# A change to a kernel

A Trainium2 kernel in raw Bass. Each change is traced through the code before it is run; then its result is given, and at the end why.

## The inputs

From the reference program:

~~~python
kernel_name = 'mk_early_fusion_embed_d1_tok_img256_r4_ea58ef'
~~~

The reference program's inputs, by name, type and shape:

~~~text
x: float32 [2, 64, 64, 64]
x_txt: int32 [2, 512]
fside_BS_continuous_positions: float32 [2, 512]
L0_tok_qkv_w: float32 [192, 64]
L0_tok_qkv_b: float32 [192]
L0_tok_proj_w: float32 [64, 64]
L0_tok_proj_b: float32 [64]
L0_txt_emb: float32 [64, 64]
L0_txt_locality_shapes: float32 [64, 4]
L0_txt_w1: float32 [128, 64, 7]
L0_txt_b1: float32 [128]
L0_txt_w2: float32 [64, 128, 5]
L0_txt_b2: float32 [64]
L0_txt_w3: float32 [1, 64, 3]
L0_txt_b3: float32 [1]
L0_txt_multiscale_widths: float32 [4]
L0_txt_scale_weights: float32 [4]
L0_attn_ln1_g: float32 [2, 64]
L0_attn_ln1_b: float32 [2, 64]
L0_attn_w_qkv: float32 [2, 64, 192]
L0_attn_w_out: float32 [2, 64, 64]
L0_attn_b_out: float32 [2, 64]
L0_attn_res_w: float32 [2, 8, 1, 33, 1]
L0_attn_ln2_g: float32 [2, 64]
L0_attn_ln2_b: float32 [2, 64]
L0_attn_w1: float32 [2, 64, 128]
L0_attn_b1: float32 [2, 128]
L0_attn_w2: float32 [2, 128, 64]
L0_attn_b2: float32 [2, 64]
L0_ffn_gate_w: float32 [64, 16]
L0_ffn_gate_b: float32 [16]
L0_ffn_w1: float32 [16, 64, 128]
L0_ffn_w2: float32 [16, 64, 128]
L0_ffn_w3: float32 [16, 128, 64]
~~~

## The kernel

This version passes the check below. Parts that the changes do not touch are left out, as marked.

~~~python
from contextlib import ExitStack
import numpy as np
import concourse.bass as bass
from concourse import mybir
F32 = mybir.dt.float32
F16 = mybir.dt.float16
I32 = mybir.dt.int32
ALU = mybir.AluOpType
ACT = mybir.ActivationFunctionType
AX = mybir.AxisListType
P = 128
B = 2
C = 64
NH = 8
HD = C // NH
IMG = 64
WIN = 8
NT_IMG = IMG * IMG // P
S_TXT = 512
NT = NT_IMG + S_TXT // P
N_TOK = NT * P
M = 64
GROUP = N_TOK // M
CHUNK = 512
NCH = N_TOK // CHUNK
TPC = CHUNK // P
NS = 4
ROUND = 1.5 * 2.0 ** 23
def pipelined(eng, n, stages):
# ... lines 30 to 60 left out
def wait_alone(eng, sem, value, passed):
    eng.wait_ge(sem, value)
    eng.sem_inc(passed, 1)
class Steps:
    def __init__(self, eng, sem):
        self.eng, self.sem, self.base, self.n = eng, sem, 0, 0
    def tick(self, ins):
        ins.then_inc(self.sem, 1)
        self.n += 1
    def hold(self):
        self.eng.wait_ge(self.sem, self.base + self.n)
    def enter(self, i, per):
        self.outer, self.per = (self.base, self.n), per
        self.base, self.n = self.base + self.n + i * per, 0
    def leave(self, turns):
# ... lines 76 to 82 stand in the diff
    HP = NH // 2
    sb = lambda n, s: ctx.enter_context(nc.sbuf_tensor(n, s, F32))
    x_in = sb("x_in", [P, 2, TPC, B, C])
# ... lines 86 to 98 stand in the diff
    s_ra = sem("rope_terms_ready")
    s_rd = sem("rope_done")
# ... lines 101 to 163 stand in the diff
    scores = sb("scores", [P, 4, NH * C])
    probs = sb("probs", [P, 4, NH * C])
    probsT = sb("probsT", [P, 4, NH * C])
    V1 = HD + 1
    v_diag = sb("v_diag", [P, 4, HP, B, 2, V1])
    row_max = sb("row_max", [P, 4, NH])
    row_inv = sb("row_inv", [P, 2, 2, NH])
    att = sb("att", [P, 2, 2, NH, HD])
    attT = sb("attT", [P, 2, P])
    proj = sb("proj", [P, NROW, WIN, C])
# ... lines 174 to 185 left out
    s_ptc = sem("window_probsT_copied")
    s_pv = sem("window_pv")
    s_iv = sem("window_inverse")
    s_at = sem("window_att")
    s_ot = sem("window_attT")
    s_otc = sem("window_attT_copied")
    s_pr = sem("window_projected")
    s_prc = sem("window_projected_copied")
    s_init = sem("window_init")
    s_out = sem("h_img_stored")
    turns = NW // 4
    pair = lambda i, lane: 2 * i + lane
    win = lambda i, lane, u: 4 * i + 2 * lane + u
    def window(t, i, lane, u):
        v = t[:, :, :].rearrange("p r (w n) -> p (r w) n", n=C).rearrange("p (i k) n -> p i k n", k=4)
        return v[:, i, 2 * lane + u].rearrange("p (a n) -> p a n", a=1)
    with nc.Block() as block:
        @block.gpsimd
        def _(pool):
            batches = W("batch_of").rearrange("p (b n) -> p b n", n=1).broadcast_to([P, B, C])
            heads = W("head_of").rearrange("p (h n) -> p h n", n=1).broadcast_to([P, NH, C])
            with pool.Fori(0, turns) as i:
                for lane in range(2):
                    for u in range(2):
                        k = 2 * lane + u
                        pool.wait_ge(s_opu, win(i, lane, u) + 1)
                        pool.tensor_tensor(q_diag[:, k], window(qT, i, lane, u).broadcast_to([P, B, C]), batches,
# ... lines 213 to 218 stand in the diff
            pe.sem_inc(s_vu, 2)
            pe.sem_inc(s_prc, 2)
            pe.wait_ge(s_init, 2)
            def product(i, lane):
                for u in range(2):
                    k = 2 * lane + u
# ... lines 225 to 234 left out
            def transposes(i, lane):
                for u in range(2):
                    k = 2 * lane + u
                    pe.wait_ge(s_e, win(i, lane, u) + 1)
                    for n in range(HP):
                        ins = pe.transpose(ps[:, k, n * P:(n + 1) * P], probs[:, k, n * P:(n + 1) * P], ident)
                    ins.then_inc(s_pt, 1)
            def outputs(i, lane):
                pe.wait_ge(s_vd, pair(i, lane) + 1)
                pe.wait_ge(s_prc, pair(i, lane) + 1)
# ... lines 245 to 252 left out
            def turned(i, lane):
                pe.wait_ge(s_at, pair(i, lane) + 1)
                pe.transpose(ps[:, 6 + lane, 3 * P:4 * P], att[:, lane].rearrange("p u h d -> p (u h d)"),
                             ident).then_inc(s_ot, 1)
# ... lines 257 to 262 left out
        def _(dve):
# ... lines 264 to 270 left out
            def softmax(i, lane):
                s3 = lambda k: ps[:, k, :].rearrange("p (h n) -> p h n", h=NH)
                for u in range(2):
                    dve.wait_ge(s_s, win(i, lane, u) + 1)
                    dve.sem_inc(s_opu, 1)
                    k = 2 * lane + u
                    dve.tensor_reduce(row_max[:, k], s3(k), AX.X, ALU.max).then_inc(s_mx, 1)
                for u in range(2):
# ... lines 279 to 281 left out
                    dve.tensor_tensor(scores[:, k].rearrange("p (h n) -> p h n", h=NH), s3(k), wide,
                                      ALU.subtract).then_inc(s_sub, 1)
            def values(i, lane):
                dve.wait_ge(s_v, pair(i, lane) + 1)
                dve.sem_inc(s_vu, 1)
                for u in range(2):
                    for hp in range(2):
                        rows = slice(hp * C, (hp + 1) * C)
                        src = ps[rows, 4 + lane, u * P:(u + 1) * P].rearrange("p (b n h d) -> p b n h d", b=B, n=HP, h=2)
                        ins = dve.tensor_tensor(
                            v_diag[rows, 2 * lane + u, :, :, hp, 0:HD].rearrange("p n b d -> p b n d"),
                            src[:, :, :, hp], bias_v[rows, :, :, hp], ALU.add)
                ins.then_inc(s_vd, 1)
            def normalise(i, lane):
                dve.wait_ge(s_pv, pair(i, lane) + 1)
                out = ps[:, 6 + lane, 0:2 * HP * 4 * V1].rearrange("p (n b h e) -> p n b h e", n=2 * HP, b=B, h=2)
                for b in range(B):
                    rows = slice(b * C, (b + 1) * C)
                    ins = dve.reciprocal(row_inv[rows, lane].rearrange("p u (n h) -> p (u n) h", h=2),
# ... lines 301 to 303 left out
                for b in range(B):
                    rows = slice(b * C, (b + 1) * C)
                    inv = row_inv[rows, lane].rearrange("p u (n h e) -> p (u n) h e", h=2, e=1)
                    ins = dve.tensor_tensor(att[rows, lane].rearrange("p u (n h) d -> p (u n) h d", h=2),
                                            out[rows, :, b, :, 0:HD], inv.broadcast_to([C, 2 * HP, 2, HD]), ALU.mult)
                ins.then_inc(s_at, 1)
            def projected(i, lane):
                dve.wait_ge(s_pr, pair(i, lane) + 1)
# ... lines 312 to 317 stand in the diff
            def twice(i, lane):
                for u in range(2):
                    k = 2 * lane + u
                    if u == 0:
                        act.wait_ge(s_vu, pair(i, lane) + 1)
                    act.activation(x_twice[:, k], window(xT, i, lane, u).broadcast_to([P, 2, C]),
                                   ACT.Copy).then_inc(s_xt, 1)
# ... lines 325 to 329 left out
            def probabilities(i, lane):
                for u in range(2):
                    k = 2 * lane + u
                    act.wait_ge(s_pt, win(i, lane, u) + 1)
                    act.activation(probsT[:, k], ps[:, k, :], ACT.Copy).then_inc(s_ptc, 1)
            def turned(i, lane):
# ... lines 336 to 352 stand in the diff
    E = C + 4
    TWO_PI = 6.283185
    K1, K2, K3 = 7, 5, 3
    sb = lambda n, s, d=F32: ctx.enter_context(nc.sbuf_tensor(n, s, d))
    W = lambda n: cols.view(wt, n)
    byte = sb("byte", [P, B, S_TXT], I32)
    pos = sb("pos", [P, B, S_TXT])
    PAIRS = (K1 + 1) // 2
# ... lines 361 to 364 left out
    gath = sb("gathered", [P, TILES, E])
# ... lines 366 to 390 left out
    s_a = sem("turns_shifted")
# ... lines 392 to 402 left out
    s_h = sem("text_h_ready")
    tile = lambda st, b: b * TT + st
    with nc.Block() as block:
        @block.sync
        def _(sp):
            sp.dma_start(byte[:, :, :], bytes_rep).then_inc(s_in, 16)
            sp.dma_start(pos[:, :, :], positions_rep).then_inc(s_in, 16)
        @block.vector
        def _(dve):
# ... lines 412 to 421 left out
            for half in range(2):
                dve.wait_ge(s_ga, half + 1)
                n = TILES // 2
                dve.tensor_copy(gath[:, half * n:(half + 1) * n], ps[:, 2 + half, 0:n * E].rearrange(
                    "p (t e) -> p t e", e=E)).then_inc(s_gc, 1)
# ... lines 427 to 439 left out
            def arguments(n):
# ... lines 441 to 451 left out
                dve.tensor_scalar(turns[:], z[:, b], phase[:, t:t + 1], None, ALU.add).then_inc(s_a, 1)
                dve.wait_ge(s_a, n + 1)
                dve.tensor_scalar(wave[:, st, b], turns[:], ROUND, ROUND, ALU.add,
                                  ALU.subtract).then_inc(s_d, 1)
                dve.wait_ge(s_d, n + 1)
                dve.tensor_tensor(wave[:, st, b], turns[:], wave[:, st, b], ALU.subtract).then_inc(s_r, 1)
# ... lines 458 to 486 left out
            ins.then_inc(s_h, 1)
        @block.tensor
        def _(pe):
# ... lines 490 to 496 left out
            w1 = W("conv1").rearrange("i (k o) -> i k o", k=PAIRS)
# ... lines 498 to 502 left out
            w2 = W("conv2").rearrange("i (k o) -> i k o", k=K2)
# ... lines 504 to 529 left out
        def _(act):
# ... lines 531 to 540 left out
            for b in range(B):
                act.wait_ge(s_c1, b + 1)
                act.activation(conv1[:, b, K2 // 2:K2 // 2 + S_TXT], ps[:, b, :], ACT.Gelu,
                               bias=W("bias1")).then_inc(s_g1, 1)
            square(0)
            for b in range(B):
                act.wait_ge(s_c2, b + 1)
                act.activation(conv2[:, b, K3 // 2:K3 // 2 + S_TXT], ps[0:C, 4 + b, :], ACT.Gelu,
                               bias=W("bias2")).then_inc(s_g2, 1)
# ... lines 550 to 563 left out
def text_columns(i):
    c = Columns()
    rep = lambda a: np.tile(np.asarray(a).reshape(1, -1), (P, 1))
    w1 = i["L0_txt_w1"].transpose(2, 1, 0)
    w1 = np.concatenate([w1, np.zeros_like(w1[:1])]).reshape(-1, 2 * C, w1.shape[2])
# ... lines 569 to 582 left out
class Norm:
# ... lines 584 to 586 left out
        sb = lambda n, s: ctx.enter_context(nc.sbuf_tensor(f"{name}_{n}", s, F32))
# ... lines 588 to 592 left out
        sem = lambda n: ctx.enter_context(nc.semaphore(f"{name}_{n}"))
        self.s_dve, self.s_c, self.s_sq, self.s_var, self.s_sd = map(sem, ("dve", "centred", "squared", "var", "dev"))
# ... lines 595 to 601 left out
    def run(self, src, turn):
        PT, n = self.PARTS, NT // self.PARTS * B
        small = lambda a, k: a[:, :, :].rearrange("p t b -> p (t b)")[:, k * n:(k + 1) * n]
        with self.nc.sbuf_tensor(f"norm_square_{next(self.names)}", [P, NT, B, C], F32) as square, \
# ... lines 606 to 631 left out
            def _(act):
                for k in range(PT):
                    act.wait_ge(self.s_c, PT * turn + k + 1)
                    act.activation(self.rows(square, k), self.rows(self.centred, k), ACT.Square).then_inc(self.s_sq, 1)
                for k in range(PT):
                    act.wait_ge(self.s_var, PT * turn + k + 1)
                    act.activation(small(self.rstd, k), small(self.rstd, k), ACT.Sqrt).then_inc(self.s_sd, 1)
class Layer:
    QK_PEAK = 2.0 ** 14
    HP = NH // 2
# ... lines 642 to 646 left out
        self.nc, self.ctx, self.ps, self.hh = nc, ctx, ps, hh
        self.W = lambda n: cols.view(weights, n)
        self.y = self.sb("y", [P, NT, B, C])
        self.scale = self.sb("qk_scale", [P, 2])
        self.unscale = self.sb("qk_unscale", [P, 1])
        self.sems = {}
    def sb(self, n, s, ctx=None, dtype=F32):
        return (ctx or self.ctx).enter_context(self.nc.sbuf_tensor(n, s, dtype))
    def sem(self, name):
        if name not in self.sems:
            self.sems[name] = self.ctx.enter_context(self.nc.semaphore(name))
        return self.sems[name]
# ... lines 659 to 672 left out
def later(i):
    return not (isinstance(i, int) and i == 0)
def first_norm(nc, ctx, norm, y, turn):
    s_y = ctx.enter_context(nc.semaphore("y_ready"))
    with nc.Block() as block:
        @block.vector
        def _(dve):
            with dve.Fori(0, NCH // Layer.U) as i:
                for u in range(Layer.U):
                    normed(dve, norm, chunk_of(y, i, u), i, u).then_inc(s_y, 1)
            dve.wait_ge(s_y, NCH)
def project_values(L, turn, norm, xnT, V, V_padded):
    nc, ps, W = L.nc, L.ps, L.W
    sem = L.sem
    s_n, s_t, s_xT = (sem("normed_" + n) for n in ("ready", "transposed", "xT_ready"))
    s_xu, s_v, s_vc = (sem("norm1_" + n) for n in ("xT_copied", "values", "values_copied"))
    s_most, s_all = sem("scale_most"), sem("lm_all_max")
# ... lines 690 to 692 left out
    with ExitStack() as stage:
# ... lines 694 to 697 left out
        with nc.Block() as block:
# ... lines 699 to 735 left out
                def transposes(i, lane):
                    pe.wait_ge(s_n, at_n(i, lane) + 1)
                    if later(i):
                        pe.wait_ge(s_xT, at_n(i, lane) - 1)
                    for t in range(TPH):
                        ins = pe.transpose(ps[:, lane, t * P:(t + 1) * P], xn[:, lane, t].rearrange("p b c -> p (b c)"),
                                           W("ident"))
                    ins.then_inc(s_t, 1)
# ... lines 744 to 753 left out
            def _(act):
                def turned(i, lane):
                    act.wait_ge(s_t, at_n(i, lane) + 1)
                    if later(i):
                        act.wait_ge(s_v, at(i, lane) - 1)
                        act.wait_ge(s_xu, at(i, lane) - 1)
                    act.activation(xs[:, lane], ps[:, lane, 0:HALF], ACT.Identity, bias=W("ln1_b"),
                                   scale=W("ln1_g")).then_inc(s_xT, 1)
                pipelined(act, NU, [(0, turned)])
            @block.gpsimd
            def _(pool):
                wait_alone(pool, s_most, turn + 1, sem("waits_passed"))
                pool.partition_all_reduce(bound[:], most[:, 0:2], P, bass.bass_isa.ReduceOp.max).then_inc(s_all, 1)
                def kept(i, lane):
                    wait_alone(pool, s_xT, at_n(i, lane) + 1, sem("waits_passed"))
                    out = xnT[:, :].rearrange("p (i k n) -> p i k n", k=2, n=HALF)[:, i, lane]
                    pool.tensor_copy(out, xs[:, lane]).then_inc(s_xu, 1)
                pipelined(pool, NU, [(0, kept)])
def landmarks(L, turn, xnT, q12, k12, X_diag, XT_diag, Z, ZT, ZT_diag):
    nc, ps, W, sem = L.nc, L.ps, L.W, L.sem
    G = B * NH
    SCALE = float(HD) ** -0.5
    STEPS, BEFORE_EXP = 26, 13
    s_s, s_pr, s_b, s_at, s_e, s_tr, s_mx, s_ar, s_m2, s_wd, s_p1 = (sem("lm_" + n) for n in (
        "dve", "projected", "diag", "scores", "exp", "transposed", "max", "all_max", "inputs", "by_head", "part1"))
    with ExitStack() as stage:
# ... lines 780 to 783 left out
        X = L.sb("X", [P, NH, M], stage)
# ... lines 785 to 790 left out
        inv = L.sb("lm_inv", [P, 1], stage)
        rows = lambda b: slice(b * M, (b + 1) * M)
        with nc.Block() as block:
            @block.vector
            def _(dve):
# ... lines 796 to 841 left out
                st.tick(dve.tensor_reduce(sm[:, 1], XT_diag[:].rearrange("p h b m -> p h (b m)"), AX.X, ALU.add,
                                          apply_absolute_value=True))
# ... lines 844 to 872 left out
            def _(act):
                act.wait_ge(s_s, turn * STEPS + BEFORE_EXP)
                act.activation(X[:], X[:], ACT.Exp).then_inc(s_e, 1)
                for k, parts in enumerate((q12, k12)):
                    act.wait_ge(s_wd, 2 * turn + k + 1)
                    act.activation(parts[:, 0], wide_qk[:, k], ACT.Copy).then_inc(s_p1, 1)
# ... lines 879 to 907 left out
def landmark_values(L, turn, xnT, V, q12, O, XT_diag, Z, ZT, ZT_diag):
    nc, ps, W, sem = L.nc, L.ps, L.W, L.sem
    HP, VP, ITERS = L.HP, L.VP, L.ITERS
# ... lines 911 to 922 left out
    with ExitStack() as stage:
        kT = L.sb("lv_kT", [P, B, CHUNK], stage, F16)
# ... lines 925 to 944 left out
        rows = lambda b: slice(b * M, (b + 1) * M)
# ... lines 946 to 952 left out
        with nc.Block() as block:
            @block.tensor
            def _(pe):
                def keys(c, b):
                    if not (isinstance(c, int) and c == 0 and b == 0):
                        pe.wait_ge(s_k2, k_of(c, b))
                    chunk = xnT[:, :].rearrange("p (c n) -> p c n", n=CHUNK)[:, c]
# ... lines 960 to 975 left out
                def transposes(c, s):
                    hf = s % 2
                    for k in range(2):
                        pe.wait_ge(s_e, 2 * u_of(c, s) + k + 1)
                        for t in range(TPC):
                            ins = pe.transpose(ps[:, 2 * hf + k, t * P:(t + 1) * P],
                                               pr[:, hf, k, t * P:(t + 1) * P], W("ident"))
                        ins.then_inc(s_t, 1)
# ... lines 984 to 1027 left out
            def _(dve):
# ... lines 1029 to 1048 left out
                def sums(c, s):
# ... lines 1050 to 1088 left out
            def _(act):
# ... lines 1090 to 1107 left out
                def scaled(out, count):
# ... lines 1109 to 1124 left out
            def _(pool):
                batches = W("batch_of").rearrange("p (h b m) -> p h b m", h=1, m=1).broadcast_to([P, NH, B, M])
                twice = lambda a: a.rearrange("p h (n m) -> p h n m", n=1).broadcast_to([P, NH, B, M])
                with pool.Fori(0, ITERS) as i:
                    wait_alone(pool, s_c, c_of(i) + 3, sem("waits_passed"))
                    pool.tensor_tensor(T_diag[:], twice(T[:, 0]), batches, ALU.mult).then_inc(s_td2, 1)
                    wait_alone(pool, s_z, z_of(i) + 2, sem("waits_passed"))
                    pool.tensor_tensor(ZT_diag[:], twice(ZT[:]), batches, ALU.mult).then_inc(s_zd, 1)
def landmark_weights(L, turn, O, ZT_diag, w_diag):
    nc, ps, W, sem = L.nc, L.ps, L.W, L.sem
    HP, V1, G = L.HP, L.V1, B * L.HP
    s_i, s_p, s_d = (sem("lw_" + n) for n in ("init", "product", "diag"))
    with ExitStack() as stage:
        inv = L.sb("lw_inv", [P, G], stage)
# ... lines 1139 to 1167 left out
            def _(pe):
                wait_alone(pe, s_i, 10 * turn + 10, L.sem("waits_passed"))
                for h in range(NH):
                    ins = pe.matmul(ps[:, 0, h * HD:(h + 1) * HD], ZT_diag[:, h].rearrange("p b m -> p (b m)"),
                                    O0[:, h // 2, h % 2], start=True, stop=True)
                ins.then_inc(s_p, 1)
def value_convolution(L, turn, V, res):
    nc, ps, W, sem = L.nc, L.ps, L.W, L.sem
# ... lines 1176 to 1178 left out
    before = W("band_before").rearrange("p (h n) -> p h n", h=NH)
    after = W("band_after").rearrange("p (h n) -> p h n", h=NH)
# ... lines 1181 to 1200 left out
        def _(dve):
            copy(dve, dve.tensor_copy, 0)
def attend(L, turn, xnT, k12, w_diag, res, y):
    nc, ps, W, sem = L.nc, L.ps, L.W, L.sem
    HP, V1 = L.HP, L.V1
    s_qp, s_qc, s_s, s_mx, s_sub, s_e, s_t, s_tc, s_pv, s_iv, s_a, s_ar, s_ot, s_otc, s_pr, s_y, s_b = (
# ... lines 1207 to 1210 left out
    with ExitStack() as stage:
        qT = L.sb("at_qT", [P, 2, B, P], stage, F16)
# ... lines 1213 to 1216 left out
        inv = L.sb("at_inv", [P, 2, B * NH], stage)
# ... lines 1218 to 1222 left out
        with nc.Block() as block:
            @block.tensor
            def _(pe):
# ... lines 1226 to 1239 left out
                def transposes(i, lane):
                    for b in range(B):
                        k = 2 * lane + b
                        pe.wait_ge(s_e, n(i, lane, b) + 1)
                        for p in range(HP):
                            ins = pe.transpose(ps[:, k, p * P:(p + 1) * P], sc[:, k, p * P:(p + 1) * P], W("ident"))
                        ins.then_inc(s_t, 1)
# ... lines 1247 to 1254 left out
                def turned(i, lane):
                    pe.wait_ge(s_ar, m(i, lane) + 1)
                    ahead = min(3, NT - 1 - 2 * i - lane) if isinstance(i, int) else 3
                    pe.wait_ge(s_q2, m(i, lane) + ahead + 1)
                    pe.transpose(ps[:, 6 + lane, 2 * P:3 * P], o[:, lane].rearrange("p b h d -> p (b h d)"),
                                 W("ident")).then_inc(s_ot, 1)
# ... lines 1261 to 1303 left out
            def _(pool):
                wide = W("b_out").rearrange("p (t b c) -> p t b c", t=1, b=1).broadcast_to([P, TPC, B, C])
                with pool.Fori(0, NCH) as c:
                    rows = y[:, :, :, :].rearrange("p (c t) b e -> p c t b e", t=TPC)[:, c]
                    pool.tensor_tensor(rows, rows, wide, ALU.add).then_inc(s_b, 1)
            @block.scalar
            def _(act):
# ... lines 1311 to 1316 left out
                def exponentials(i, lane):
                    for b in range(B):
                        k = 2 * lane + b
                        act.wait_ge(s_sub, n(i, lane, b) + 1)
                        act.activation(sc[:, k], sc[:, k], ACT.Exp, scale=L.unscale[:]).then_inc(s_e, 1)
                def probabilities(i, lane):
                    for b in range(B):
                        k = 2 * lane + b
                        act.wait_ge(s_t, n(i, lane, b) + 1)
                        act.activation(prT[:, k], ps[:, k, :].rearrange("p (h n) -> p h n", n=P),
                                       ACT.Copy).then_inc(s_tc, 1)
                def turned(i, lane):
                    act.wait_ge(s_ot, m(i, lane) + 1)
                    act.activation(oT[:, lane], ps[:, 6 + lane, 2 * P:3 * P], ACT.Copy).then_inc(s_otc, 1)
                pipelined(act, NT, [(3, probabilities), (4, turned), (2, exponentials), (0, queries)])
def feed_forward(L, turn, norm, y):
    nc, ps, W, sem = L.nc, L.ps, L.W, L.sem
    s_n, s_t, s_x = (sem("normed_" + n) for n in ("ready", "transposed", "xT_ready"))
    s_h, s_g, s_o, s_b, s_y = (sem("ff_" + n) for n in ("hidden", "gelu", "out", "bias_added", "y"))
# ... lines 1336 to 1338 left out
    with ExitStack() as stage:
# ... lines 1340 to 1343 left out
        with nc.Block() as block:
            @block.gpsimd
            def _(pool):
                wide = W("b2").rearrange("p (t b c) -> p t b c", t=1, b=1).broadcast_to([P, TPH, B, C])
                def bias(i, lane):
                    pool.tensor_tensor(half_of(y, i, lane), half_of(y, i, lane), wide, ALU.add).then_inc(s_b, 1)
                pipelined(pool, NU, [(0, bias)])
            @block.vector
            def _(dve):
# ... lines 1353 to 1356 left out
                def add(i, lane):
                    dve.wait_ge(s_o, at(i, lane) + 1)
                    dve.wait_ge(s_b, at(i, lane) + 1)
# ... lines 1360 to 1363 left out
            def _(pe):
                def transposes(i, lane):
                    pe.wait_ge(s_n, at_n(i, lane) + 1)
                    if later(i):
                        pe.wait_ge(s_x, at_n(i, lane) - 1)
                    for t in range(TPH):
                        ins = pe.transpose(ps[:, lane, t * P:(t + 1) * P], xn[:, lane, t].rearrange("p b c -> p (b c)"),
                                           W("ident"))
                    ins.then_inc(s_t, 1)
                def hidden(i, lane):
                    pe.wait_ge(s_x, at_n(i, lane) + 1)
# ... lines 1375 to 1379 left out
                    ins.then_inc(s_h, 1)
# ... lines 1381 to 1391 left out
            def _(act):
                def turned(i, lane):
                    act.wait_ge(s_t, at_n(i, lane) + 1)
                    if later(i):
                        act.wait_ge(s_h, at(i, lane) - 1)
                    act.activation(xs[:, lane], ps[:, lane, 0:HALF], ACT.Identity, bias=W("ln2_b"),
                                   scale=W("ln2_g")).then_inc(s_x, 1)
                def gelu(i, lane):
                    act.wait_ge(s_h, at(i, lane) + 1)
                    if later(i):
                        act.wait_ge(s_o, at(i, lane) - 1)
                    act.activation(hd[:, lane].rearrange("p b n -> p (b n)"), ps[:, 2 + lane, :], ACT.Gelu,
                                   bias=W("b1")).then_inc(s_g, 1)
                act.activation(unused[:], W("b1"), ACT.Gelu)
                pipelined(act, NU, [(2, gelu), (1, turned)])
def attention_layer(L, turn, norm, weights, w_att, s_l):
    with L.nc.Block() as block:
        @block.sync
        def _(sp):
            sp.dma_start(weights[:], w_att[turn]).then_inc(s_l, 16)
    y, HP = L.y, L.HP
    with ExitStack() as stage:
        norm.run(y, 1 + 2 * turn)
        with L.nc.Block() as block:
            @block.sync
            def _(sp):
                wait_alone(sp, s_l, 16 * turn + 16, L.sem("waits_passed"))
# ... lines 1419 to 1437 left out
NE = 16
HID = 128
TOP = 2
class Experts:
    X_SCALE = 2.0 ** 10
    W_PEAK = 2.0 ** 10
    QUARTERS = 4
    def __init__(self, nc, ctx):
        self.nc = nc
        sb = lambda n, s, d=F16: ctx.enter_context(nc.sbuf_tensor("moe_" + n, s, d))
        self.w_a = sb("w_part1", [P, NE, 2 * HID])
        self.w_b = sb("w_part2", [P, NE, 2 * HID])
        self.down = sb("down", [P, NE, C], F32)
        self.unscale = sb("unscale", [P, 1], F32)
        self.s_load, self.s_dve, self.s_all, self.s_w, self.s_a, self.s_b = (
            ctx.enter_context(nc.semaphore("moe_" + n)) for n in (
                "weights_loaded", "dve", "peak_of_all", "w_scaled", "w_part1", "w_part2"))
    def place(self, ctx):
        sb = lambda n, s: ctx.enter_context(self.nc.sbuf_tensor("moe_" + n, s, F32))
        self.raw = sb("raw", [P, NE, 2 * HID])
        self.scaled = sb("scaled", [P, NE, 2 * HID])
        self.peak = sb("peak", [P, 1])
        self.all = sb("peak_of_all", [P, 1])
        self.inv = sb("scale", [P, 1])
    def load(self, sp, w1, w2, w3):
        for half in range(2):
            for k, w in enumerate((w1, w2)):
# ... lines 1465 to 1504 stand in the diff
        "ready", "transposed", "xT_ready", "part1", "part2", "logits", "logits_copied"))
    s_d, s_e = sem("dve"), sem("exp")
    with ExitStack() as stage:
        sb = lambda n, s, d=F32: stage.enter_context(nc.sbuf_tensor("rt_" + n, s, d))
        xn = sb("xn", [P, B, TPC, 2, C])
        xs = sb("xs", [P, B, CHUNK])
        x1 = sb("x_part1", [P, B, CHUNK], F16)
# ... lines 1512 to 1517 left out
        later = lambda c: not (isinstance(c, int) and c == 0)
        cols = lambda t, c, b, rows: t[rows, b].rearrange("p (c n) -> p c n", n=CHUNK)[:, c]
        lower, upper = slice(0, C), slice(C, P)
        with nc.Block() as block:
            @block.vector
            def _(dve):
                def normalise(c, b):
                    if later(c):
                        dve.wait_ge(s_t, u_of(c, b) - 1)
                    r = norm.rstd[:, :, :].rearrange("p (c t) (b n) -> p c t b n", t=TPC, n=1)[:, c, :, b]
                    x = norm.centred[:, :, :, :].rearrange("p (c t) b n -> p c t b n", t=TPC)[:, c, :, b]
                    for n in range(2):
                        ins = dve.tensor_tensor(xn[:, b, :, n], x, r.broadcast_to([P, TPC, C]), ALU.mult)
                    ins.then_inc(s_n, 1)
                def part2(c, b):
                    dve.wait_ge(s_x, u_of(c, b) + 1)
                    dve.wait_ge(s_1, u_of(c, b) + 1)
                    dve.scalar_tensor_tensor(cols(x12, c, b, upper), xs[upper, b], Experts.X_SCALE, x1[upper, b],
                                             ALU.mult, ALU.subtract).then_inc(s_2, 1)
                def logits(c, b):
                    dve.wait_ge(s_l, u_of(c, b) + 1)
                    out = prob[:, :, :].rearrange("p (c t b) e -> p c t b e", t=TPC, b=B)[:, c, :, b]
                    bias = W("gate_b").rearrange("p (t e) -> p t e", t=1).broadcast_to([P, TPC, NE])
                    dve.tensor_tensor(out, ps[:, 2 + b, 0:TPC * NE].rearrange("p (t e) -> p t e", t=TPC), bias,
# ... lines 1542 to 1572 left out
            def _(pe):
                def transposes(c, b):
                    pe.wait_ge(s_n, u_of(c, b) + 1)
                    if later(c):
                        pe.wait_ge(s_1, u_of(c, b) - 1)
                    for t in range(TPC):
                        ins = pe.transpose(ps[:, b, t * P:(t + 1) * P], xn[:, b, t].rearrange("p n c -> p (n c)"),
                                           W("ident"))
                    ins.then_inc(s_t, 1)
                def logits(c, b):
                    pe.wait_ge(s_x, u_of(c, b) + 1)
# ... lines 1584 to 1591 left out
            def _(act):
                def part1(c, b):
# ... lines 1594 to 1597 left out
                    act.activation(xs[:, b], ps[:, b, :], ACT.Copy).then_inc(s_x, 1)
                    act.activation(cols(x12, c, b, lower), ps[lower, b, :], ACT.Copy, scale=Experts.X_SCALE)
                    act.activation(x1[upper, b], ps[upper, b, :], ACT.Copy, scale=Experts.X_SCALE).then_inc(s_1, 1)
# ... lines 1601 to 1603 left out
def experts(nc, ctx, ps, E, x12, gate, hh, out, s_o):
    sem = lambda n: ctx.enter_context(nc.semaphore("moe_" + n))
    s_h1, s_h2, s_sl, s_hd, s_z, s_gu, s_acc = map(sem, (
        "h1", "h2", "silu", "hidden", "out", "out_used", "summed"))
    sb = lambda n, s: ctx.enter_context(nc.sbuf_tensor("moe_" + n, s, F32))
# ... lines 1609 to 1634 left out
    with nc.Block() as block:
        @block.tensor
        def _(pe):
            def hidden(e, c, b):
                cols = lambda t: t[:, b].rearrange("p (c n) -> p c n", n=CHUNK)[:, c]
                for k, done in enumerate((s_h1, s_h2)):
# ... lines 1641 to 1643 left out
                    pe.matmul(out, w(E.w_b), cols(x12), start=False, stop=True).then_inc(done, 1)
# ... lines 1645 to 1653 left out
        def _(act):
            act.activation(unused[:], E.down[:, 0, 0:1], ACT.Silu)
            with act.Fori(0, NE) as e:
                with act.Fori(0, NCH) as c:
                    for b in range(B):
                        act.wait_ge(s_h1, unit(e, c, b) + 1)
                        act.activation(silu[:, b], ps[:, b, :], ACT.Silu, scale=E.unscale[:]).then_inc(s_sl, 1)
        @block.vector
        def _(dve):
            dve.sem_inc(s_gu, 2)
# ... lines 1664 to 1668 left out
            def weigh(e, c, b):
# ... lines 1670 to 1672 left out
                dve.tensor_tensor(gated[:, b], ps[:, 4 + b, 0:TPC * C].rearrange("p (t n) -> p t n", n=C),
                                  gt.broadcast_to([P, TPC, C]), ALU.mult).then_inc(s_gu, 1)
            in_order(dve, multiply, weigh)
        @block.gpsimd
        def _(pool):
            pool.sem_inc(s_acc, 2)
            with pool.Fori(0, NE) as e:
                with pool.Fori(0, NCH) as c:
                    for b in range(B):
                        pool.wait_ge(s_gu, unit(e, c, b) + 3)
                        pool.wait_ge(s_acc, unit(e, c, b) + 2)
                        rows = hh[:, :, :, :].rearrange("p (c t) b n -> p c b t n", t=TPC)[:, c, b]
                        pool.tensor_tensor(rows, rows, gated[:, b], ALU.add).then_inc(s_acc, 1)
            pool.wait_ge(s_acc, unit(NE, 0, 0) + 2)
        @block.sync
        def _(sp):
            with sp.Fori(0, NCH) as c:
                for b in range(B):
                    sp.wait_ge(s_acc, unit(NE - 1, c, b) + 3)
                    rows = hh[:, :, :, :].rearrange("p (c t) b n -> p c b t n", t=TPC)[:, c, b]
                    sp.dma_start(out[b].rearrange("(c t p) n -> p c t n", p=P, t=TPC)[:, c], rows).then_inc(s_o, 16)
            sp.wait_ge(s_o, 16 * B * NCH)
# ... lines 1695 to 1734 left out
    near, before, after = (banded(s).transpose(1, 0, 2) for s in (0, -P, P))
# ... lines 1736 to 1738 left out
def build(nc, x, bytes_rep, positions_rep, w_img, w_txt, w_att, w_moe, w1, w2, w3, h_img, out, cols):
    with ExitStack() as ctx:
        ps = ctx.enter_context(nc.psum_tensor("ps", [P, 8, 512], F32))
        hh = ctx.enter_context(nc.sbuf_tensor("hh", [P, NT, B, C], F32))
        sem = lambda n: ctx.enter_context(nc.semaphore(n))
        s_w = sem("weights_loaded")
        s_h = sem("h_loaded")
        def load(stage, name, src, n, wait=True):
            tile = stage.enter_context(nc.sbuf_tensor(name, list(src.shape), F32))
            with nc.Block() as block:
                @block.sync
                def _(sp):
                    sp.dma_start(tile[:], src).then_inc(s_w, 16)
                    if wait:
                        sp.wait_ge(s_w, 16 * n)
            return tile
        with ExitStack() as stage:
            wt = load(stage, "weights_txt", w_txt, 1)
            text_field(nc, stage, sem, ps, bytes_rep, positions_rep, wt, cols["txt"], hh)
        E = Experts(nc, ctx)
# ... lines 1759 to 1773 stand in the diff
        with ExitStack() as stage:
            weights = stage.enter_context(nc.sbuf_tensor("weights_att", [P, cols["att"].width], F32))
            L = Layer(nc, stage, ps, hh, weights, cols["att"])
            first_norm(nc, stage, norm, L.y, 0)
            with nc.Block() as block:
                @block.gpsimd
                def _(pool):
                    for name in ("pinv_copied", "pinv_diag"):
                        pool.sem_inc(L.sem(name), 1)
            with nc.Fori(0, 2) as turn:
                attention_layer(L, turn, norm, weights, w_att, s_l)
            with nc.Block() as block:
# ... lines 1786 to 1792 stand in the diff
            with nc.Block() as block:
                @block.sync
                def _(sp):
                    sp.wait_ge(s_w, 16 * 3)
            x12 = stage.enter_context(nc.sbuf_tensor("x_parts", [P, B, N_TOK], F16))
            gate = stage.enter_context(nc.sbuf_tensor("gate", [P, NT, B, NE], F32))
            route(nc, stage, ps, norm, x12, gate, lambda n: cols["moe"].view(wm, n))
            experts(nc, stage, ps, E, x12, gate, hh, out, sem("out_stored"))
# ... lines 1801 to 1803 left out
def image_columns(i):
    c = Columns()
    w, bias = i["L0_tok_qkv_w"], i["L0_tok_qkv_b"]
    pair = np.arange(C) ^ 1
    wq, wk, wv = w[0:C], w[C:2 * C], w[2 * C:3 * C]
    bq, bk, bv = bias[0:C], bias[C:2 * C], bias[2 * C:3 * C]
    all_rows = (0, P)
    c.add("ident", all_rows, np.eye(P, dtype=np.float32))
    for name, m in (("wq", wq), ("wq_pair", wq[pair]), ("wk", wk), ("wk_pair", wk[pair]), ("wv", wv)):
        c.add(name, all_rows, both(m.T))
    c.add("bias", all_rows, np.stack([np.tile(m, B) for m in (bq, bq[pair], bk, bk[pair])], 1))
# ... lines 1815 to 1820 left out
    y, xx = np.divmod(np.arange(WIN * WIN), WIN)
# ... lines 1822 to 1824 left out
    c.add("cos", all_rows, np.tile(np.cos(ang), (B, 1)))
    c.add("sin", all_rows, np.tile(np.sin(ang) * sign, (B, 1)))
# ... lines 1827 to 1829 left out
def kernel(**inputs):
# ... lines 1831 to 1834 left out
    cols = {"img": image_columns(i), "txt": text_columns(i), "att": layers[0], "moe": moe_columns(i)}
# ... lines 1836 to 1847 left out
    h_img = nc.dram_tensor("h_img", (B, IMG * IMG, C), F32, kind="Internal").ap()
# ... lines 1849 to 1852 left out
~~~

## The check

Each version is built for the chip and then run in the instruction-level simulator with its race detector on. The run must end, and the outputs must be finite and agree with the reference within bounds. A version can fail by a data race, a semaphore race, a deadlock, NaN or inf, wrong values, a read of memory that it has not written, or a refusal by the build. The simulator fills memory that was never written with NaN and refuses most reads of bytes that still belong to an earlier tile.

## Change 1, to the kernel above

~~~diff
--- before.py
+++ after.py
@@ -76,7 +76,7 @@
         assert self.n == self.per, (self.n, self.per)
         base, n = self.outer
         self.base, self.n = base, n + turns * self.per
-def image_attention(nc, ctx, sem, ps, x, wa, cols, h_img, load_more):
+def image_attention(nc, ctx, sem, ps, x, wa, cols, h_img, hh, s_h, weights_loaded, load_more, finish):
     NROW = IMG // WIN
     NW = NROW * WIN
     SCALE = float(HD) ** -0.5
@@ -86,13 +86,12 @@
     xT = sb("xT", [P, NROW, CHUNK])
     qT = sb("qT", [P, NROW, CHUNK])
     kT = sb("kT", [P, NROW, CHUNK])
-    rope_a = sb("rope_a", [P, 2, CHUNK])
-    rope_b = sb("rope_b", [P, 2, CHUNK])
+    rope_a = sb("rope_a", [P, 2, 2, CHUNK])
+    rope_b = sb("rope_b", [P, 2, 2, CHUNK])
     W = lambda n: cols.view(wa, n)
     ident = W("ident")
     over_windows = lambda n: W(n).rearrange("p (w n) -> p w n", w=1).broadcast_to([P, WIN, WIN * WIN])
     s_x = [sem("x_loaded_0"), sem("x_loaded_1")]
-    s_xu = sem("x_used")
     s_tr = sem("x_transposed")
     s_xT = sem("xT_ready")
     s_qk = sem("qk_projected")
@@ -101,63 +100,65 @@
     with nc.Block() as block:
         @block.sync
         def _(sp):
-            with sp.Fori(0, NROW // 2) as i:
-                for u in range(2):
-                    sp.wait_ge(s_xu, 2 * i + u + 1)
-                    for b in range(B):
-                        rows = x[b].rearrange("(i u t y) x c -> i u (y x) t c", u=2, t=TPC, y=2)
-                        sp.dma_start(x_in[:, u, :, b, :], rows[i, u]).then_inc(s_x[u], 16)
+            def fetch(i, u):
+                if later(i):
+                    sp.wait_ge(s_tr, 2 * i + u - 1)
+                for b in range(B):
+                    rows = x[b].rearrange("(i u t y) x c -> i u (y x) t c", u=2, t=TPC, y=2)
+                    sp.dma_start(x_in[:, u, :, b, :], rows[i, u]).then_inc(s_x[u], 16)
+            pipelined(sp, NROW, [(0, fetch)])
+            load_more(sp)
         @block.tensor
         def _(pe):
-            pe.sem_inc(s_xu, 2)
-            pe.sem_inc(s_ra, 4)
-            with pe.Fori(0, NROW // 2) as i:
-                for u in range(2):
-                    pe.wait_ge(s_x[u], 32 * i + 32)
-                    for t in range(TPC):
-                        ins = pe.transpose(ps[:, 0, t * P:(t + 1) * P],
-                                           x_in[:, u, t].rearrange("p b c -> p (b c)"), ident)
-                    ins.then_inc(s_tr, 1)
-                    pe.wait_ge(s_tr, 2 * i + u + 1)
-                    pe.sem_inc(s_xu, 1)
-                    pe.wait_ge(s_xT, 2 * i + u + 1)
-                    pe.wait_ge(s_ra, 4 * (2 * i + u) + 4)
-                    chunk = xT[:, :, :].rearrange("p (i u) n -> p i u n", u=2)[:, i, u]
-                    for n, name in enumerate(("wq", "wq_pair", "wk", "wk_pair")):
-                        pe.matmul(ps[:, 1 + n, :], W(name), chunk, start=True, stop=True).then_inc(s_qk, 1)
+            weights_loaded(pe)
+            def transposes(i, u):
+                pe.wait_ge(s_x[u], 32 * i + 32)
+                if later(i):
+                    pe.wait_ge(s_xT, 2 * i + u - 1)
+                for t in range(TPC):
+                    ins = pe.transpose(ps[:, (0, 5)[u], t * P:(t + 1) * P],
+                                       x_in[:, u, t].rearrange("p b c -> p (b c)"), ident)
+                ins.then_inc(s_tr, 1)
+            def projections(i, u):
+                pe.wait_ge(s_xT, 2 * i + u + 1)
+                chunk = xT[:, :, :].rearrange("p (i u) n -> p i u n", u=2)[:, i, u]
+                for n, name in enumerate(("wq", "wq_pair", "wk", "wk_pair")):
+                    if later(i) or u:
+                        pe.wait_ge(s_ra, 4 * (2 * i + u) - 3 + n)
+                    pe.matmul(ps[:, 1 + n, :], W(name), chunk, start=True, stop=True).then_inc(s_qk, 1)
+            pipelined(pe, NROW, [(0, transposes), (1, projections)])
         @block.scalar
         def _(act):
-            with act.Fori(0, NROW // 2) as i:
-                for u in range(2):
-                    act.wait_ge(s_tr, 2 * i + u + 1)
-                    out = xT[:, :, :].rearrange("p (i u) (w y x) -> p i u y w x", u=2, y=WIN, x=WIN)[:, i, u]
-                    for y in range(WIN):
-                        ins = act.activation(out[:, y], ps[:, 0, y * IMG:(y + 1) * IMG].rearrange(
-                            "p (w x) -> p w x", x=WIN), ACT.Copy)
-                    ins.then_inc(s_xT, 1)
+            def turned(i, u):
+                act.wait_ge(s_tr, 2 * i + u + 1)
+                out = xT[:, :, :].rearrange("p (i u) (w y x) -> p i u y w x", u=2, y=WIN, x=WIN)[:, i, u]
+                for y in range(WIN):
+                    ins = act.activation(out[:, y], ps[:, (0, 5)[u], y * IMG:(y + 1) * IMG].rearrange(
+                        "p (w x) -> p w x", x=WIN), ACT.Copy)
+                ins.then_inc(s_xT, 1)
+            pipelined(act, NROW, [(0, turned)])
         @block.vector
         def _(dve):
-            dve.sem_inc(s_rd, 1)
-            with dve.Fori(0, NROW // 2) as i:
-                for u in range(2):
-                    for n in range(4):
-                        dve.wait_ge(s_qk, 4 * (2 * i + u) + n + 1)
-                        if n == 0:
-                            dve.wait_ge(s_rd, 2 * i + u + 1)
-                        out = (rope_a, rope_b)[n % 2][:, n // 2, :].rearrange("p (w n) -> p w n", w=WIN)
-                        dve.scalar_tensor_tensor(
-                            out=out, in0=ps[:, 1 + n, :].rearrange("p (w n) -> p w n", w=WIN),
-                            scalar=W("bias")[:, n:n + 1], in1=over_windows(("cos", "sin")[n % 2]),
-                            op0=ALU.add, op1=ALU.mult).then_inc(s_ra, 1)
+            def rotated(i, u):
+                if later(i):
+                    dve.wait_ge(s_rd, 2 * i + u - 1)
+                for n in range(4):
+                    dve.wait_ge(s_qk, 4 * (2 * i + u) + n + 1)
+                    out = (rope_a, rope_b)[n % 2][:, u, n // 2, :].rearrange("p (w n) -> p w n", w=WIN)
+                    dve.scalar_tensor_tensor(
+                        out=out, in0=ps[:, 1 + n, :].rearrange("p (w n) -> p w n", w=WIN),
+                        scalar=W("bias")[:, n:n + 1], in1=over_windows(("cos", "sin")[n % 2]),
+                        op0=ALU.add, op1=ALU.mult).then_inc(s_ra, 1)
+            pipelined(dve, NROW, [(0, rotated)])
         @block.gpsimd
         def _(pool):
-            with pool.Fori(0, NROW // 2) as i:
-                for u in range(2):
-                    pool.wait_ge(s_ra, 4 * (2 * i + u) + 8)
-                    for n, dst in enumerate((qT, kT)):
-                        out = dst[:, :, :].rearrange("p (i u) n -> p i u n", u=2)[:, i, u]
-                        ins = pool.tensor_tensor(out, rope_a[:, n], rope_b[:, n], ALU.add)
-                    ins.then_inc(s_rd, 1)
+            def sums(i, u):
+                pool.wait_ge(s_ra, 4 * (2 * i + u) + 4)
+                for n, dst in enumerate((qT, kT)):
+                    out = dst[:, :, :].rearrange("p (i u) n -> p i u n", u=2)[:, i, u]
+                    ins = pool.tensor_tensor(out, rope_a[:, u, n], rope_b[:, u, n], ALU.add)
+                ins.then_inc(s_rd, 1)
+            pipelined(pool, NROW, [(0, sums)])
     q_diag = sb("q_diag", [P, 4, B, C])
     k_diag = sb("k_diag", [P, 4, NH, C])
     x_twice = sb("x_twice", [P, 4, 2, C])
@@ -213,6 +214,7 @@
                                            ALU.mult)
                         pool.tensor_tensor(k_diag[:, k], window(kT, i, lane, u).broadcast_to([P, NH, C]), heads,
                                            ALU.mult).then_inc(s_op, 1)
+            finish["gpsimd"](pool)
         @block.tensor
         def _(pe):
             pe.sem_inc(s_opu, 4)
@@ -312,6 +314,7 @@
                 dst = proj[:, :, :, :].rearrange("p r w c -> p (r w c)").rearrange("p (i k n) -> p i k n", k=2, n=2 * C)
                 dve.tensor_tensor(dst[:, i, lane], ps[:, 6 + lane, 0:P], W("bias_proj"), ALU.add).then_inc(s_prc, 1)
             pipelined(dve, 2 * turns, [(0, softmax), (1, normalise), (0, values), (2, projected)])
+            finish["vector"](dve)
         @block.scalar
         def _(act):
             act.activation(warm[:], ident[:, 0:1], ACT.Exp)
@@ -336,17 +339,27 @@
                 act.wait_ge(s_ot, pair(i, lane) + 1)
                 act.activation(attT[:, lane], ps[:, 6 + lane, 3 * P:4 * P], ACT.Copy).then_inc(s_otc, 1)
             pipelined(act, 2 * turns, [(1, probabilities), (0, twice), (2, turned), (0, exponentials)])
+            finish["scalar"](act)
         @block.sync
         def _(sp):
-            load_more(sp)
-            with sp.Fori(0, NROW) as r:
+            def store(r):
                 sp.wait_ge(s_prc, (r + 1) * (WIN // 2) + 2)
                 for b in range(B):
                     dst = h_img[b].rearrange("(r y w x) c -> r y x w c", r=NROW, y=WIN, w=WIN)
                     for y in range(WIN):
                         p0 = b * C + y * WIN
                         sp.dma_start(dst[r, y], proj[p0:p0 + WIN, r]).then_inc(s_out, 16)
-            sp.wait_ge(s_out, 16 * B * WIN * NROW)
+            def reload(r):
+                sp.wait_ge(s_out, 16 * B * WIN * (r + 1))
+                for b in range(B):
+                    rows = hh[:, 0:NT_IMG, b, :].rearrange("p (r t) c -> p r t c", r=NROW)[:, r]
+                    sp.dma_start(rows, h_img[b].rearrange("(r t p) c -> p r t c", p=P, r=NROW)[:, r]).then_inc(s_h, 16)
+            store(0)
+            with sp.Fori(0, NROW - 1) as r:
+                store(r + 1)
+                reload(r)
+            reload(NROW - 1)
+            sp.wait_ge(s_h, 16 * B * NROW)
 def text_field(nc, ctx, sem, ps, bytes_rep, positions_rep, wt, cols, hh):
     TT = S_TXT // P
     TILES = B * TT
@@ -1465,40 +1478,35 @@
                 sp.dma_start(self.raw[half * C:(half + 1) * C, :, k * HID:(k + 1) * HID],
                              w.rearrange("e c h -> c e h")).then_inc(self.s_load, 16)
         sp.dma_start(self.down[:], w3.rearrange("e h c -> h e c")).then_inc(self.s_load, 16)
-    def split(self, block):
+    def quarters(self, t):
         n = NE // self.QUARTERS
-        part = lambda t, q: t[:, q * n:(q + 1) * n, :]
-        @block.vector
-        def _(dve):
-            dve.wait_ge(self.s_load, 16 * 5)
-            dve.tensor_reduce(self.peak[:], self.raw[:].rearrange("p e h -> p (e h)"), AX.X, ALU.max,
-                              apply_absolute_value=True).then_inc(self.s_dve, 1)
-            dve.wait_ge(self.s_all, 1)
-            dve.tensor_scalar(self.inv[:], self.all[:], 1e-30, None, ALU.max).then_inc(self.s_dve, 1)
-            dve.wait_ge(self.s_dve, 2)
-            dve.tensor_scalar(self.unscale[:], self.inv[:], 1.0 / (self.X_SCALE * self.W_PEAK), None,
-                              ALU.mult).then_inc(self.s_dve, 1)
-            dve.wait_ge(self.s_dve, 3)
-            dve.reciprocal(self.inv[:], self.inv[:]).then_inc(self.s_dve, 1)
-            dve.wait_ge(self.s_dve, 4)
-            for q in range(self.QUARTERS):
-                dve.tensor_scalar(part(self.scaled, q), part(self.raw, q), self.inv[:], self.W_PEAK, ALU.mult,
-                                  ALU.mult).then_inc(self.s_w, 1)
-            for q in range(self.QUARTERS):
-                dve.wait_ge(self.s_a, q + 1)
-                dve.wait_ge(self.s_w, q + 1)
-                dve.tensor_tensor(part(self.w_b, q), part(self.scaled, q), part(self.w_a, q),
-                                  ALU.subtract).then_inc(self.s_b, 1)
-            dve.wait_ge(self.s_b, self.QUARTERS)
-        @block.gpsimd
-        def _(pool):
-            pool.wait_ge(self.s_dve, 1)
-            pool.partition_all_reduce(self.all[:], self.peak[:], P, bass.bass_isa.ReduceOp.max).then_inc(self.s_all, 1)
-        @block.scalar
-        def _(act):
-            for q in range(self.QUARTERS):
-                act.wait_ge(self.s_w, q + 1)
-                act.activation(part(self.w_a, q), part(self.scaled, q), ACT.Copy).then_inc(self.s_a, 1)
+        return [t[:, q * n:(q + 1) * n, :] for q in range(self.QUARTERS)]
+    def split_vector(self, dve):
+        dve.wait_ge(self.s_load, 16 * 5)
+        dve.tensor_reduce(self.peak[:], self.raw[:].rearrange("p e h -> p (e h)"), AX.X, ALU.max,
+                          apply_absolute_value=True).then_inc(self.s_dve, 1)
+        dve.wait_ge(self.s_all, 1)
+        dve.tensor_scalar(self.inv[:], self.all[:], 1e-30, None, ALU.max).then_inc(self.s_dve, 1)
+        dve.wait_ge(self.s_dve, 2)
+        dve.tensor_scalar(self.unscale[:], self.inv[:], 1.0 / (self.X_SCALE * self.W_PEAK), None,
+                          ALU.mult).then_inc(self.s_dve, 1)
+        dve.wait_ge(self.s_dve, 3)
+        dve.reciprocal(self.inv[:], self.inv[:]).then_inc(self.s_dve, 1)
+        dve.wait_ge(self.s_dve, 4)
+        for scaled, raw in zip(self.quarters(self.scaled), self.quarters(self.raw)):
+            dve.tensor_scalar(scaled, raw, self.inv[:], self.W_PEAK, ALU.mult, ALU.mult).then_inc(self.s_w, 1)
+        for q, (b, scaled, a) in enumerate(zip(*map(self.quarters, (self.w_b, self.scaled, self.w_a)))):
+            dve.wait_ge(self.s_a, q + 1)
+            dve.wait_ge(self.s_w, q + 1)
+            dve.tensor_tensor(b, scaled, a, ALU.subtract).then_inc(self.s_b, 1)
+        dve.wait_ge(self.s_b, self.QUARTERS)
+    def split_gpsimd(self, pool):
+        pool.wait_ge(self.s_dve, 1)
+        pool.partition_all_reduce(self.all[:], self.peak[:], P, bass.bass_isa.ReduceOp.max).then_inc(self.s_all, 1)
+    def split_scalar(self, act):
+        for q, (a, scaled) in enumerate(zip(self.quarters(self.w_a), self.quarters(self.scaled))):
+            act.wait_ge(self.s_w, q + 1)
+            act.activation(a, scaled, ACT.Copy).then_inc(self.s_a, 1)
 def route(nc, ctx, ps, norm, x12, gate, W):
     sem = lambda n: ctx.enter_context(nc.semaphore("route_" + n))
     s_n, s_t, s_x, s_1, s_2, s_l, s_lg = map(sem, (
@@ -1759,15 +1767,10 @@
         with ExitStack() as raw:
             E.place(raw)
             with ExitStack() as stage:
-                wa = load(stage, "weights_img", w_img, 2)
-                image_attention(nc, stage, sem, ps, x, wa, cols["img"], h_img, lambda sp: E.load(sp, w1, w2, w3))
-            with nc.Block() as block:
-                @block.sync
-                def _(sp):
-                    for b in range(B):
-                        sp.dma_start(hh[:, 0:NT_IMG, b, :], h_img[b].rearrange("(t p) c -> p t c", p=P)).then_inc(s_h, 16)
-                    sp.wait_ge(s_h, 16 * B)
-                E.split(block)
+                wa = load(stage, "weights_img", w_img, 2, False)
+                image_attention(nc, stage, sem, ps, x, wa, cols["img"], h_img, hh, s_h,
+                                lambda pe: pe.wait_ge(s_w, 16 * 2), lambda sp: E.load(sp, w1, w2, w3),
+                                {"vector": E.split_vector, "scalar": E.split_scalar, "gpsimd": E.split_gpsimd})
         norm = Norm(nc, ctx, "norm")
         norm.run(hh, 0)
         s_l = sem("layer_weights_loaded")
@@ -1786,7 +1789,7 @@
                 @block.vector
                 def _(dve):
                     dve.tensor_tensor(hh[:], hh[:], L.y[:], ALU.add).then_inc(s_h, 1)
-                    dve.wait_ge(s_h, 16 * B + 1)
+                    dve.wait_ge(s_h, 16 * B * (IMG // WIN) + 1)
         with ExitStack() as stage:
             wm = load(stage, "weights_moe", w_moe, 3, False)
             norm.run(hh, 5)
~~~

### Trace

1. The hunks, in order.
   - `image_attention` gains `hh`, `s_h`, `weights_loaded` and `finish`.
   - `rope_a` and `rope_b` gain a lane dimension, and `s_xu` goes.
   - Projection block: `fetch`, `transposes`, `projections`, `turned`, `rotated` and `sums` run under `pipelined`. Transposes use banks 0 and 5. The presets on `s_ra` and `s_rd` go.
   - `load_more` moves to the end of the first block's sync stream.
   - Window block: `finish` calls follow the vector, scalar and gpsimd work. Sync gets `store` and `reload`, touching `s_prc`, `s_out`, `s_h`, `h_img`, `proj` and `hh`.
   - `Experts.split` becomes three engine functions.
   - `build`: the image weights load without a wait, the block that loaded `hh` goes, and a later `s_h` total changes.

2. Does anything read `wa` before it lands? `weights_loaded` makes the tensor engine wait for `s_w` 32: 16 from the text load, already waited for, plus 16 from this one. In the first block the vector engine reads `bias`, `cos` and `sin` only after `s_qk`, which a matmul raises after that wait. Scalar and gpsimd read no weights there. The window block follows the first one. Covered.

3. `x_in` reuse. `fetch(1, 0)` waits for `s_tr` 1, the transposes of unit 0. `fetch(3, 1)` waits for 6, and unit 5 is the previous user of lane 1, completing at count 6. `s_x[u]` receives 32 per trip and the transposes wait for 32i+32. The next pair on that lane is issued only after those transposes, so no later increment can help meet the wait. Sound.

4. Transposed banks. Transposes of (1, 0) overwrite bank 0 after `s_xT` 1, when the copies of unit 0 are done. For (3, 1), `s_xT` 6 covers unit 5. Banks 1 to 4 belong to the projections, so bank 5 is separate. Each `turned` writes its own slice of `xT`, and `projections` waits for `s_xT` 2i+u+1.

5. Projection banks without the preset. Unit 0 needs no wait. Unit 1, n = 0 to 3, waits for `s_ra` 1 to 4, exactly the vector read of bank 1+n for unit 0. Unit 7 waits for 25 to 28, the reads of unit 6. For the rope lanes, (1, 0) waits for `s_rd` 1 and (3, 1) for 6. `sums` waits for 4, 8, up to 32, all four terms of its unit. The counts agree with the removed presets. The body of `pipelined` is left out, but the passing code already uses it with this (i, lane) convention.

6. Space. Each rope tile grows by 4096 bytes. `hh` is 18432; the expert tiles take 8192+8192+4096+16384+16384 = 53248 plus a few words. `x_in` is 4096, `xT`, `qT` and `kT` 49152, and the ropes now 16384. The visible window tiles are 2048+8192+2048+24576+2304+1024+1024+16384 = 57600, plus small rows. The sum is about 198.9 thousand bytes, against roughly 212992 usable. The full width of `wa` is not printed. Its visible columns, ident (128), five weight groups of 128, and the tables, come to only a few kilobytes, so a refusal is unlikely.

7. The expert split. `load_more` issues five DMAs on `s_load` and `split_vector` waits for 80, the total. Gpsimd waits for `s_dve` 1, vector waits for `s_all` 1, scalar for `s_w` q+1, and vector for `s_a` q+1. Each `finish` comes after that engine's window work, and no window work waits on a split semaphore. There is no cycle. The quarters slice the same ranges as before.

8. `reload` indices. Image row block r holds 8 × 64 = 512 tokens, which is four tiles of 128. `store(r)` writes image rows 8r to 8r+7 and `reload(r)` reads tokens 512r to 512r+511, the same bytes. `store(r)` waits for `s_prc` 4(r+1)+2. A row has eight windows, four pairs, and the preset is 2. `proj` is ready.

9. Does the wait before `reload` prove that `store(r)` has landed? Each `store` issues B × WIN = 16 DMAs at 16 each, so 256 on the single `s_out`. The stream is `store(0)`, then in trip r = 0 `store(1)`, then `reload(0)` with `sp.wait_ge(s_out, 16 * B * WIN * (r + 1))`, that is 256. At that wait 32 DMAs may be outstanding, able to bring `s_out` to 512. Nothing waited for `store(0)` before `store(1)` was issued: the `s_prc` 10 wait concerns vector writes to `proj` only.

10. Following it. Suppose one DMA of `store(0)` has not completed while some increments of `store(1)` have landed. `s_out` can then reach 256 without it, the wait for 256 passes, and `reload(0)` reads `h_img` rows that the missing DMA still writes. Being on one sync queue does not close this. The Trainium skill's page on DMA says completion is not FIFO per issuing engine, and that two DMAs in flight on one semaphore can meet a wait for the earlier one early. It asks for one semaphore per in-flight slot.

11. Other trips. At r = 3, stores 0 to 4 can supply 1280 and the wait is 1024, so `store(4)` can stand in for part of `store(3)`. At r = 6, the wait of 1792 faces up to 2048. Only the last `reload(7)` waits for 2048, the full total. The old code also waited only for the full 2048 on `s_out`, so the intermediate waits are new.

12. The hoisted `hh` loads themselves target slots 0 to 31, disjoint from the four text slots, and no window engine reads them. `s_h` reaches 16 × 2 × 8 = 256, is waited for in full, and the later add waits for 257. Consistent.

13. Weighing. The pipelined projection block, the deferred weight wait and the split all close. The seven intermediate waits on `s_out` can be met by increments of the following store, on the first trip already. The consequence is an unordered DRAM read of `h_img`, but the ambiguous wait comes first. A usual schedule might give right values, yet a detector that checks ordering should flag it. The forecast is a semaphore race, with a data race on `h_img` as the nearest alternative.

Verdict before the run: it fails with a semaphore race (chance of passing: 10 in 100).

### Result

The version failed with a semaphore race.

~~~text
SemaphoreRace: SP (I-7219) waits for semaphore $161 h_img_stored >= 256, which can be met by SP (I-1562) (incremented it to 16), SP (I-1563) (incremented it to 32), SP (I-1564) (incremented it to 48), SP (I-1565) (incremented it to 64), SP (I-1566) (incremented it to 80), SP (I-1567) (incremented it to 96), SP (I-1568) (incremented it to 112), SP (I-1569) (incremented it to 128), SP (I-1570) (incremented it to 144), SP (I-1571) (incremented it to 160), SP (I-1572) (incremented it to 176), SP (I-1573) (incremented it to 192), SP (I-1574) (incremented it to 208), SP (I-1575) (incremented it to 224), SP (I-1576) (incremented it to 240), SP (I-1577) (incremented it to 256) and also by SP (I-1602) (incremented it to 272), SP (I-1613) (incremented it to 288), SP (I-1624) (incremented it to 304), SP (I-1635) (incremented it to 320), SP (I-1646) (incremented it to 336), SP (I-1657) (incremented 
~~~

## Trying a fix

Steps 9 to 11 found it. I-7219 is `reload(0)`'s wait for 256; I-1562 to I-1577 belong to `store(0)`, I-1602 onward to `store(1)`, before the message is cut. Each reload must wait before another store is issued; swapping two lines supplies that and keeps the early reload.

~~~diff
--- before.py
+++ after.py
@@ -357,6 +357,6 @@
             store(0)
             with sp.Fori(0, NROW - 1) as r:
+                reload(r)
                 store(r + 1)
-                reload(r)
             reload(NROW - 1)
             sp.wait_ge(s_h, 16 * B * NROW)
~~~

At every `s_out` wait exactly 256 * (r + 1) has been issued, so all of it must land, and later stores are ordered after the wait. `reload(NROW - 1)` still follows the last store, and `s_h` still totals 256. Space and semaphores are unchanged. No cycle arises, since window work never waits for sync. What remains is a second fault hidden behind the first, in the moved split or the left-out body of `pipelined`; that seems unlikely. Chance of passing: 88 in 100.

The patched version passed the check.

The run confirms that the swap cures the fault; it was not run on a chip. It adds more order than needed: "must wait before another store is issued" is too strong, since one semaphore per store in flight would keep `store(r + 1)` issued while `store(r)` lands, an overlap given up here. "window work never waits for sync" rests partly on left-out lines. No other printed place needs mending.

## Why change 1 failed

A count identifies a batch of DMAs only if every later increment of its semaphore is ordered after the wait, or after the increments that the wait counts. Here `store(1)` is issued before the wait of `reload(0)`, and nothing holds its increments back until all those of `store(0)` have landed. The Trainium skill's DMA page gives the reason: completion is not FIFO per issuing engine. Before the change, `s_out` was awaited only at its full total, and `hh` was loaded in a later block. On a chip the result could be wrong: `reload(0)` may read `h_img` rows not yet written, and stale values would reach `hh`.

The trace in hindsight. Steps 9 to 11 decided it, and their counts hold. Step 6 rested on the unprinted width of `wa` and on partly unprinted window tiles; the version was built and run, which settles the space doubt. Steps 3 to 5 leaned on the unprinted body of `pipelined`; the patched version keeps the projection block and passed, so the check finds no fault in it. The data race on `h_img` named as nearest alternative is the same fault's effect, and the patched version shows none.

To carry over. When a final wait for a DMA semaphore's full total is split into intermediate waits, check at each one whether DMAs of the next batch can already be issued on that semaphore. If they can, and nothing orders their increments after the ones that the wait counts, the count does not identify the batch.
